# A change to a kernel

A Trainium2 kernel in Tile. Each change is traced through the code before it is run; then its result is given, and at the end why.

## The kernel

This version passes the check below. Parts that the changes do not touch are left out, as marked.

~~~python
from contextlib import ExitStack
import concourse.bass as bass
import concourse.tile as tile
from concourse import mybir
from concourse.masks import make_identity
from concourse._compat import with_exitstack
F32 = mybir.dt.float32
AF = mybir.ActivationFunctionType
ALU = mybir.AluOpType
AX = mybir.AxisListType
DIM, HEADS, HD = 192, 6, 32
C0, C1 = 128, 64
IMG = 56
NTOK = IMG * IMG
WS, SHIFT = 7, 3
NWIN = IMG // WS
N = WS * WS
T = WS * IMG
PW = 64 + N
HALF = IMG // 2
STEPS = NWIN // 2
HID = 4 * DIM
NFC = HID // 128
RED = DIM // 4
NTAP = 4
SCALE = HD ** -0.5
EPS = 1e-5
MASKED = -3.0e38
LAST = IMG - SHIFT
PR = 14
# ... lines 31 to 58 left out
):
    nc = tc.nc
    B = x.shape[0]
    NS = B * STEPS
    ctx.enter_context(nc.allow_non_contiguous_dma(reason="parameters, once"))
    const = ctx.enter_context(tc.tile_pool(name="const", bufs=1))
    xpool = ctx.enter_context(tc.tile_pool(name="xpool", bufs=3))
    work = ctx.enter_context(tc.tile_pool(name="work", bufs=2))
    one = ctx.enter_context(tc.tile_pool(name="one", bufs=1))
    small = ctx.enter_context(tc.tile_pool(name="small", bufs=4))
    psum = ctx.enter_context(tc.tile_pool(name="psum", bufs=1, space=bass.MemoryType.PSUM))
    def bank(name, k):
        return psum.tile([128, 512], F32, tag=f"bank{k}", name=name)
    def banks(name, k):
# ... lines 73 to 271 stand in the diff
        const.tile([128, 2 * HEADS, 64], F32, tag=f"prob{i}", name=f"prob{i}") for i in range(4)
# ... lines 273 to 280 stand in the diff
        return (
            x0[:, 1:, :].rearrange("p (h r) c -> p h r c", h=2)[:, :, s : s + WS, :],
            x1[:, 1 + s : 1 + s + WS, :],
        )
    def flat_of(i):
# ... lines 286 to 292 stand in the diff
        v0, v1 = flat_of(i)
        s0 = one.tile([128, 2, T], F32, tag=f"sq0{side}", name=f"sq0_{key}")
        s1 = one.tile([128, T], F32, tag=f"sq1{side}", name=f"sq1_{key}")
        if engine is nc.scalar:
            nc.scalar.activation(s0, v0, AF.Square)
            nc.scalar.activation(s1, v1, AF.Square)
        else:
            engine.tensor_tensor(s0, v0, v0, ALU.mult)
            engine.tensor_tensor(s1, v1, v1, ALU.mult)
        sqs[key] = s0, s1
    def norm_stats(key, i, side):
        v0, v1 = flat_of(i)
        s0, s1 = sqs.pop(key)
        st = bank(f"st_{key}", side)
# ... lines 307 to 311 left out
                    mm(st[p : p + 32, :T], lhs, rhs, k == 0, k == 1)
        stats[side] = st
    def norm_devs(keys):
        sides = sorted(keys)
        d = one.tile([128, T], F32, tag="dev", name=f"dev_{keys[sides[0]]}")
        mean = {s: slice(s * 64, s * 64 + 64) for s in sides}
        var = {s: slice(64 - s * 64, 128 - s * 64) for s in sides}
        for s in sides:
            nc.scalar.activation(d[var[s]], stats[s][mean[s], :T], AF.Square)
        for s in sides:
            nc.vector.tensor_tensor(d[var[s]], stats[s][var[s], :T], d[var[s]], ALU.subtract)
        p = slice(0, 128) if len(sides) == 2 else var[sides[0]]
        nc.scalar.activation(d[p], d[p], AF.Sqrt, bias=eps_t[p])
        table(AF.Gelu)
# ... lines 326 to 332 stand in the diff
            v = one.tile([128, 2, T], F32, tag=tag, name=f"dv_{keys[side]}")
# ... lines 334 to 343 stand in the diff
        w1_ = win1[:, :, 0:N].rearrange("p w (r c) -> p r w c", c=WS)
        cut = WS - SHIFT
        for ws, cs, at, n in (
            (slice(0, NWIN - 1), slice(0, WS), SHIFT, NWIN - 1),
            (slice(NWIN - 1, NWIN), slice(0, cut), IMG - cut, 1),
            (slice(NWIN - 1, NWIN), slice(cut, WS), 0, 1),
        ):
            m = n * (cs.stop - cs.start)
# ... lines 352 to 358 stand in the diff
                    ALU.mult,
# ... lines 360 to 366 stand in the diff
                    ALU.mult,
                )
    def norm2_scale(i, dv):
        v0, v1 = flat_of(i)
        y0 = one.tile([128, 2, T], F32, tag="yn0", name=f"yn0_{i}")
        y1 = one.tile([128, T], F32, tag="yn1", name=f"yn1_{i}")
        nc.gpsimd.tensor_tensor(y0, v0, dv, ALU.mult)
        for h in range(2):
            p = slice(h * 64, h * 64 + 64)
            nc.gpsimd.tensor_tensor(y1[p], v1[p], dv[p, h], ALU.mult)
        return y0, y1
    def long(dst, w, cols, r0, start):
        for h in range(2):
            mm(dst[h], w[:, 0, cols], r0[h], start, not start)
# ... lines 381 to 384 left out
    def attention_qk(i):
        r0 = [win0[:, h, :, 0:N] for h in range(2)]
        r1 = win1[:, :, 0:N]
        q4 = one.tile([128, 2, T], F32, tag="q4", name=f"q4_{i}")
        q2 = one.tile([128, T], F32, tag="q2", name=f"q2_{i}")
# ... lines 390 to 398 left out
        pk, pq, pe = ps
# ... lines 400 to 409 left out
        for a in range(2):
# ... lines 411 to 413 left out
            for h in range(2):
                p = slice(64 + h * HD, 64 + (h + 1) * HD)
                g = a * 2 + h
                nc.scalar.activation(
# ... lines 418 to 420 left out
                    bias=qkb[p, 2:3],
                )
        return q4, q2
    def attention_v(i):
        pvs = [banks(f"pv_{i}_{blk}", k) for blk, k in ((0, 2), (1, 0))]
        def at(blk, e, h):
# ... lines 427 to 443 left out
        whole(1, False)
        return pvs
    def attention_v_out(pvs):
        for blk, pv in enumerate(pvs):
            src = pv.rearrange("p h (w n) -> p h w n", w=2)[:, :, :, 0:DIM]
            src = src.rearrange("p h w (g j d) -> p h w g j d", j=2, d=HD)
            for s in range(2):
                for j in range(2):
                    for h in range(2):
                        dst = vbd[j * 64 : j * 64 + N, h].rearrange(
                            "p (b w s) g (j d) -> p b w s g j d", b=2, s=2, j=2
                        )[:, blk, :, s, :, j, :]
                        f = src[s * 64 : s * 64 + N, h, :, :, j, :]
                        if j == 0:
# ... lines 458 to 464 stand in the diff
            sc = banks(f"sc_{i}_{wp}", (1, 2, 0, 1)[wp])
            for g in range(3):
                for r in range(2):
                    p = slice(r * 64, r * 64 + 64)
                    for s in range(2):
                        w = wp * 2 + s
                        m = 64 - s * (64 - N)
                        cols = slice(w * N, w * N + m)
                        mm(
                            sc[s * 64 : s * 64 + m, r, g * 2 * N : (g + 1) * 2 * N],
                            q4[p, g, cols] if g < 2 else q2[p, cols],
                            kbd[p, g, w].rearrange("p h t -> p (h t)"),
                            True,
                            True,
# ... lines 479 to 481 left out
            nc.vector.tensor_tensor(e, sc[:PW, :, : HEADS * N], rel, ALU.add)
            es.append(e)
            ehs.append(e.rearrange("p a (h k) -> p (a h) k", k=N))
        def top(wp):
            t = small.tile([PW, 2 * HEADS, 1], F32, tag="top", name=f"top_{i}_{wp}")
            nc.vector.tensor_reduce(t, ehs[wp], AX.X, ALU.max)
            nc.vector.tensor_tensor(
                ehs[wp], ehs[wp], t.broadcast_to([PW, 2 * HEADS, N]), ALU.subtract
            )
            nc.scalar.activation(es[wp], es[wp], AF.Exp)
        def share(wp):
            t = small.tile([PW, 2 * HEADS, 1], F32, tag="tot", name=f"tot_{i}_{wp}")
            nc.vector.tensor_reduce(t, ehs[wp], AX.X, ALU.add)
            nc.vector.reciprocal(t, t)
# ... lines 496 to 512 stand in the diff
            for g in range(3):
                h = a * HEADS + 2 * g
                nc.tensor.transpose(
                    pt[:, a, g * PW : (g + 1) * PW],
                    prob[wp][:PW, h : h + 2, :].rearrange("p h k -> p (h k)"),
                    ident[:PW, :PW],
                )
        prt = one.tile([128, 2, 3 * PW], F32, tag="prt", name=f"prt_{i}_{wp}", bufs=4)
        nc.scalar.copy(prt, pt[:, :, : 3 * PW])
        return prt
    def attention_weigh(po, po1, wp, prt):
        for s in range(2):
            w = wp * 2 + s
            for a, g in ((0, 0), (0, 1), (1, 0), (1, 1), (0, 2), (1, 2)):
                r, k = (g, a) if g < 2 else (a, 2)
                o = po[:, a] if g < 2 else po1
                at = (g if g < 2 else a) * 64
# ... lines 530 to 536 left out
    def attention_values(i, prts):
        po, po1 = banks(f"po_{i}", 0), bank(f"po1_{i}", 1)
        for wp in range(4):
            attention_weigh(po, po1, wp, prts[wp])
        o = one.tile([128, 3, WS, NWIN, WS], F32, tag="o", name=f"o_{i}")
        for k, src in enumerate((po[:, 0], po[:, 1], po1)):
            nc.scalar.copy(
                o[:, k].rearrange("p r w c -> p w r c"),
                src[:, :T].rearrange("p (w r c) -> p w r c", r=WS, c=WS),
            )
        return o.rearrange("p k r w c -> p k (r w c)")
    def project(i, o):
        pp1, pp = bank(f"pp1_{i}", 0), banks(f"pp_{i}", 1)
        for a in range(2):
            mm(pp1[a * 64 : a * 64 + 64, :T], wp0[:, C0:DIM], o[:, a], True, False)
        mm(pp1[:, :T], wp2, o[:, 2], False, True)
        for a in range(2):
            mm(pp[:, a, :T], wp0[:, 0:C0], o[:, a], True, False)
        for a in range(2):
            p = slice(a * 64, a * 64 + 64)
            mm(pp[:, a, :T], wp1[p], o[p, 2], False, True)
        v0, v1 = rows_of(i)
        q1 = pp1[:, :T].rearrange("p (r c) -> p r c", c=IMG)
        q0 = pp[:, :, :T].rearrange("p h (r c) -> p h r c", c=IMG)
# ... lines 561 to 571 stand in the diff
        def cols(f):
            return slice(f * 128, (f + 1) * 128)
        def take(f):
            phs[f] = banks(f"ph_{i}_{f}", (1, 2, 0)[f % 3])
            dsts[f] = [phs[f][:, h, :T] for h in range(2)]
        def gelu(f):
            nc.scalar.activation(hid[:, f], phs[f][:, :, :T], AF.Gelu, bias=f1b[:, f : f + 1])
        for f in range(3):
            take(f)
            long(dsts[f], wf1, cols(f), y0, True)
        for f in range(3):
            short(dsts[f], wf1, cols(f), y1, False)
            gelu(f)
# ... lines 585 to 591 left out
    def mlp_second(i, hid, turn):
        pf1, pf = bank(f"pf1_{i}", 0), banks(f"pf_{i}", 2)
        for f in range(NFC):
            for a in range(2):
                mm(
                    pf1[a * 64 : a * 64 + 64, :T],
                    wf2[:, f, C0:DIM],
                    hid[:, f, a],
                    f == 0,
                    f == NFC - 1,
                )
        for f in range(NFC):
            for a in range(2):
                mm(pf[:, a, :T], wf2[:, f, 0:C0], hid[:, f, a], f == 0, f == NFC - 1)
            if f >= 2:
                turn(f - 2)
        return pf1, pf
    sums = {}
    def mlp_out(i, pf1, pf):
        b, s = divmod(i, STEPS)
        if s == 0:
# ... lines 613 to 622 stand in the diff
        nc.vector.tensor_reduce(pooled, sums.pop(b), AX.X, ALU.add)
        x0, x1 = images[b]
        nc.gpsimd.tensor_copy(x0[:, 0, :], x0[:, IMG, :])
# ... lines 626 to 648 stand in the diff
        y = work.tile([128, PR, IMG], F32, tag="y", name=f"y_{b}_{n}", bufs=3)
        nc.scalar.activation(
# ... lines 651 to 663 stand in the diff
                dst, src, wt[:, kc, t : t + 1], dst, ALU.mult, ALU.add
            )
        tap(0, y[:, :, 1:], up[:, :, : IMG - 1])
        tap(2, y[:, :, : IMG - 1], up[:, :, 1:])
# ... lines 668 to 674 stand in the diff
        if kc:
            halves = [(slice(h * 64, h * 64 + 64), slice(C0, DIM), lo + h * HALF) for h in range(2)]
        for p, c, at in halves:
            k = min(PR, LAST - at)
# ... lines 679 to 686 stand in the diff
        ready = []
        while k and convs and "wt" in convs[0]:
            c = convs[0]
            ready.append((c["b"], c["wt"], c["n"]))
            c["n"] += 1
            k -= 1
# ... lines 693 to 700 stand in the diff
            norm_stats(keys[0], i + 2, 0)
# ... lines 702 to 727 stand in the diff
        table(AF.Sqrt)
        ys = [(*c, conv_begin(*c)) for c in conv_ready(2)]
        prts = []
# ... lines 731 to 741 stand in the diff
            norm_squares(f"1_{i + 3}", i + 3, 0, nc.gpsimd)
        o = attention_values(i, prts) if has(i) else None
        for c in ys:
# ... lines 745 to 762 stand in the diff
    "x",
    "L0_conv_norm1_g",
    "L0_conv_norm1_b",
    "L0_conv_qkv_w",
    "L0_conv_qkv_b",
    "L0_conv_proj_w",
    "L0_conv_proj_b",
    "L0_conv_rel_bias",
    "L0_conv_norm2_g",
    "L0_conv_norm2_b",
    "L0_conv_fc1_w",
    "L0_conv_fc1_b",
    "L0_conv_fc2_w",
# ... lines 776 to 786 left out
def _window_masks():
    import numpy as np
    late = np.arange(WS) >= WS - SHIFT
    ys, xs = np.repeat(late, WS), np.tile(late, WS)
    m = np.zeros((PW, 2, 2, N), np.float32)
    for s in range(2):
        for row in range(2):
            for pair in range(2):
                cut = np.zeros((N, N), bool)
# ... lines 796 to 824 left out
~~~

## The check

Each version is built for the chip and then run in the instruction-level simulator with its race detector on. The run must end, and the outputs must be finite and agree with the reference within bounds. A version can fail by a data race, a semaphore race, a deadlock, NaN or inf, wrong values, a read of memory that it has not written, or a refusal by the build. The simulator fills memory that was never written with NaN and refuses most reads of bytes that still belong to an earlier tile. Tile gives a tile its slot at its first write; tiles of one tag take their slots in the order in which the code first writes them, while other ready work may be reordered; a deadlock over slots is found when the kernel is built.

## Change 1, to the kernel above

~~~diff
--- before.py
+++ after.py
@@ -73,199 +73,87 @@
         return psum.tile([128, 2, 512], F32, tag=f"banks{k}", name=name)
     def mm(dst, lhs, rhs, start, stop):
         nc.tensor.matmul(dst, lhs, rhs, start=start, stop=stop, skip_group_check=True)
-    def load_x(b, queue):
+    def new_x(b):
         t0 = xpool.tile([128, IMG + 1, IMG], F32, tag="x0", name=f"x0_{b}")
         t1 = xpool.tile([128, HALF + 1, IMG], F32, tag="x1", name=f"x1_{b}")
+        return t0, t1
+    def load_x(b, queue):
+        t0, t1 = new_x(b)
         queue.dma_start(t0[:, 1 : 1 + LAST], x[b, 0:C0, SHIFT:IMG])
         queue.dma_start(t0[:, 1 + LAST : 1 + IMG], x[b, 0:C0, 0:SHIFT])
         queue.dma_start(t1[0:64, 1 : 1 + HALF], x[b, C0:DIM, SHIFT : SHIFT + HALF])
         queue.dma_start(t1[64:128, 1 : 1 + LAST - HALF], x[b, C0:DIM, SHIFT + HALF : IMG])
         queue.dma_start(t1[64:128, 1 + LAST - HALF : 1 + HALF], x[b, C0:DIM, 0:SHIFT])
         return t0, t1
-    images = {0: load_x(0, nc.sync)}
-    ident = const.tile([128, 128], F32, tag="ident", name="ident")
-    make_identity(nc, ident)
-    eps_t = const.tile([128, 1], F32, tag="eps", name="eps_t")
-    nc.vector.memset(eps_t, EPS)
-    sel = const.tile([128, 3, 32], F32, tag="sel", name="sel")
-    nc.vector.memset(sel, 0.0)
-    nc.vector.memset(sel[:, 0], 1.0 / DIM)
-    nc.vector.memset(sel[0:64, 1], 1.0 / DIM)
-    nc.vector.memset(sel[64:128, 2], 1.0 / DIM)
-    ones = one.tile([128, 128], F32, tag="e", name="ones", bufs=4)
-    nc.vector.memset(ones, 1.0 / DIM)
-    def column(src, lo, name, n=128):
-        t = const.tile([n, 1], F32, tag=name, name=name)
-        nc.scalar.dma_start(t, src[lo : lo + n].rearrange("(p o) -> p o", o=1))
-        return t
-    def column2(src, name):
-        t = const.tile([128, 1], F32, tag=name, name=name)
+    def load_rows(t0, t1, b, lo, hi, queue):
         for h in range(2):
-            nc.scalar.dma_start(
-                t[h * 64 : h * 64 + 64], src[C0:DIM].rearrange("(p o) -> p o", o=1)
-            )
-        return t
-    def rows2(dst, src):
+            base = h * HALF
+            for a, e, off in (
+                (base + lo, min(base + hi, LAST), SHIFT),
+                (max(base + lo, LAST), base + hi, -LAST),
+            ):
+                if a < e:
+                    queue.dma_start(t0[:, 1 + a : 1 + e], x[b, 0:C0, a + off : e + off])
+                    queue.dma_start(
+                        t1[h * 64 : h * 64 + 64, 1 + a - base : 1 + e - base],
+                        x[b, C0:DIM, a + off : e + off],
+                    )
+    images = {}
+    def rows2(dst, src, queue):
         for h in range(2):
-            nc.scalar.dma_start(dst[h * 64 : h * 64 + 64], src[C0:DIM])
-    g10, g11 = column(norm1_g, 0, "g10"), column2(norm1_g, "g11")
-    be10, be11 = column(norm1_b, 0, "be10"), column2(norm1_b, "be11")
-    g20, g21 = column(norm2_g, 0, "g20"), column2(norm2_g, "g21")
-    be20, be21 = column(norm2_b, 0, "be20"), column2(norm2_b, "be21")
-    f2b0, f2b1 = column(fc2_b, 0, "f2b0"), column2(fc2_b, "f2b1")
-    pb0, pb1 = column(proj_b, 0, "pb0"), column2(proj_b, "pb1")
-    cb0, cb1 = column(conv_bias, 0, "cb0"), column2(conv_bias, "cb1")
-    def fold(raw0, raw1, g0, g1, dst0, dst1, n, name):
-        nc.vector.tensor_scalar(dst0, raw0, g0, None, ALU.mult)
-        nc.vector.tensor_scalar(dst1, raw1, g1, None, ALU.mult)
+            queue.dma_start(dst[h * 64 : h * 64 + 64], src[C0:DIM])
+    def columns(sources, tag, name, queue, k):
+        n = sum(count for _, count in sources)
+        rows = one.tile([n, 256], F32, tag=tag, name=f"{name}_rows")
+        at = 0
+        for src, count in sources:
+            queue.dma_start(rows[at : at + count, 0:DIM], src.rearrange("(r c) -> r c", c=DIM))
+            at += count
+        nc.vector.tensor_copy(rows[:, DIM:256], rows[:, C0:DIM])
+        pt = bank(f"{name}_p", k)
+        for c in range(2):
+            nc.tensor.transpose(
+                pt[:, c * n : (c + 1) * n], rows[:, c * 128 : (c + 1) * 128], ident[:n, :n]
+            )
+        cols = const.tile([128, 2, n], F32, tag=name, name=name)
+        nc.vector.tensor_copy(cols.rearrange("p c n -> p (c n)"), pt[:, 0 : 2 * n])
+        return [(cols[:, 0, r : r + 1], cols[:, 1, r : r + 1]) for r in range(n)]
+    def fold_scale(raw, g, dst):
+        for c in range(2):
+            nc.vector.tensor_scalar(dst[:, c], raw[:, c], g[c], None, ALU.mult)
+    def fold_means(dst, n, name, k):
         half = n // 2
-        pm = banks(f"{name}_m", 0)
+        pm = banks(f"{name}_m", k)
         for c in range(2):
             cs = slice(c * half, (c + 1) * half)
-            mm(pm[:, c, :half], ones, dst0[:, cs], True, False)
-            mm(pm[:, c, :half], ones[0:64], dst1[0:64, cs], False, True)
-        for d in (dst0, dst1):
-            dv = d.rearrange("p (c n) -> p c n", c=2)
-            nc.vector.tensor_tensor(dv, dv, pm[:, :, :half], ALU.subtract)
-    def shift(dst, raw0, raw1, lo, n, be0, be1):
-        mm(dst, raw0[:, lo : lo + n], be0, True, False)
-        mm(dst, raw1[0:64, lo : lo + n], be1[0:64], False, True)
-    raw = one.tile([128, 2, 3 * DIM], F32, tag="hid", name="raw")
-    nc.scalar.dma_start(raw[:, 0], qkv_w[0:C0])
-    rows2(raw[:, 1], qkv_w)
-    eff = one.tile([128, 2, 3 * DIM], F32, tag="kbd", name="eff")
-    fold(raw[:, 0], raw[:, 1], g10, g11, eff[:, 0], eff[:, 1], 3 * DIM, "fq")
+            mm(pm[:, c, :half], ones, dst[:, 0, cs], True, False)
+            mm(pm[:, c, :half], ones[0:64], dst[0:64, 1, cs], False, True)
+        return pm
+    def fold_center(dst, n, pm):
+        for c in range(2):
+            dv = dst[:, c].rearrange("p (c n) -> p c n", c=2)
+            nc.vector.tensor_tensor(dv, dv, pm[:, :, : n // 2], ALU.subtract)
+    def shift(dst, raw, lo, n, be):
+        mm(dst, raw[:, 0, lo : lo + n], be[0], True, False)
+        mm(dst, raw[0:64, 1, lo : lo + n], be[1][0:64], False, True)
+    ident = const.tile([128, 128], F32, tag="ident", name="ident")
+    eps_t = const.tile([128, 1], F32, tag="eps", name="eps_t")
+    junk = const.tile([1, 1], F32, tag="junk", name="junk")
+    sel = const.tile([128, 3, 32], F32, tag="sel", name="sel")
+    ones = const.tile([128, 128], F32, tag="ones", name="ones")
     wqkv = const.tile([128, 2, 3 * DIM], F32, tag="wqkv", name="wqkv")
-    for to, lo, n, s in (
-        (0, 0, 128, SCALE),
-        (128, DIM, 128, 1.0),
-        (256, 128, 64, SCALE),
-        (320, DIM + 128, 64, 1.0),
-        (384, 2 * DIM, DIM, 1.0),
-    ):
-        nc.vector.tensor_scalar(
-            wqkv[:, :, to : to + n], eff[:, :, lo : lo + n], s, None, ALU.mult
-        )
     qkb = const.tile([128, 3], F32, tag="qkb", name="qkb")
-    for dst, at, lo, n in ((0, 0, 0, 128), (1, 0, DIM, 128), (2, 0, 128, 64), (2, 64, DIM + 128, 64)):
-        nc.scalar.dma_start(
-            qkb[at : at + n, dst : dst + 1], qkv_b[lo : lo + n].rearrange("(p o) -> p o", o=1)
-        )
-    pq = bank("qkb_p", 0)
-    shift(pq[:, 0:1], raw[:, 0], raw[:, 1], 0, 128, be10, be11)
-    shift(pq[:, 1:2], raw[:, 0], raw[:, 1], DIM, 128, be10, be11)
-    shift(pq[0:64, 2:3], raw[:, 0], raw[:, 1], 128, 64, be10, be11)
-    shift(pq[64:128, 2:3], raw[:, 0], raw[:, 1], DIM + 128, 64, be10, be11)
-    nc.vector.tensor_tensor(qkb, qkb, pq[:, 0:3], ALU.add)
-    nc.vector.tensor_scalar(qkb[:, 0:1], qkb[:, 0:1], SCALE, None, ALU.mult)
-    nc.vector.tensor_scalar(qkb[0:64, 2:3], qkb[0:64, 2:3], SCALE, None, ALU.mult)
     wp0 = const.tile([128, DIM], F32, tag="wp0", name="wp0")
-    nc.scalar.dma_start(wp0, proj_w[0:C0])
     wp1 = const.tile([128, C0], F32, tag="wp1", name="wp1")
-    rows2(wp1, proj_w[:, 0:C0])
     wp2 = const.tile([128, 128], F32, tag="wp2", name="wp2")
-    nc.vector.memset(wp2, 0.0)
-    for h in range(2):
-        nc.scalar.dma_start(
-            wp2[h * 64 : h * 64 + 64, h * 64 : h * 64 + 64], proj_w[C0:DIM, C0:DIM]
-        )
-    bv0, bv1 = column(qkv_b, 2 * DIM, "bv0"), column(qkv_b, 2 * DIM + 128, "bv1", 64)
-    pv = bank("bv_p", 1)
-    shift(pv[:, 0:1], raw[:, 0], raw[:, 1], 2 * DIM, 128, be10, be11)
-    shift(pv[0:64, 1:2], raw[:, 0], raw[:, 1], 2 * DIM + 128, 64, be10, be11)
-    nc.vector.tensor_tensor(bv0, bv0, pv[:, 0:1], ALU.add)
-    nc.vector.tensor_tensor(bv1, bv1, pv[0:64, 1:2], ALU.add)
-    pv = bank("pb_p", 0)
-    mm(pv[:, 0:1], wp0[:, 0:C0], bv0, True, False)
-    mm(pv[:, 0:1], wp1[0:64], bv1, False, True)
-    for h in range(2):
-        p = slice(h * 64, h * 64 + 64)
-        mm(pv[p, 1:2], wp0[:, C0:DIM], bv0, True, False)
-        mm(pv[p, 1:2], wp2[0:64, 0:64], bv1, False, True)
-    nc.vector.tensor_tensor(pb0, pb0, pv[:, 0:1], ALU.add)
-    nc.vector.tensor_tensor(pb1, pb1, pv[:, 1:2], ALU.add)
-    rawf = one.tile([128, 2, HID], F32, tag="hid", name="rawf")
-    nc.scalar.dma_start(rawf[:, 0], fc1_w[0:C0])
-    rows2(rawf[:, 1], fc1_w)
     wf1 = const.tile([128, 2, HID], F32, tag="wf1", name="wf1")
-    fold(rawf[:, 0], rawf[:, 1], g20, g21, wf1[:, 0], wf1[:, 1], HID, "ff")
     f1b = const.tile([128, NFC], F32, tag="f1b", name="f1b")
-    nc.scalar.dma_start(f1b, fc1_b.rearrange("(f p) -> p f", p=128))
-    pf = bank("f1b_p", 1)
-    for f in range(NFC):
-        shift(pf[:, f : f + 1], rawf[:, 0], rawf[:, 1], f * 128, 128, be20, be21)
-    nc.vector.tensor_tensor(f1b, f1b, pf[:, :NFC], ALU.add)
     wf2 = const.tile([128, NFC, DIM], F32, tag="wf2", name="wf2")
-    nc.scalar.dma_start(wf2, fc2_w.rearrange("(f p) n -> p f n", p=128))
-    rel_r = work.tile([PW, N, HEADS], F32, tag="y", name="rel_r", bufs=3)
-    nc.vector.memset(rel_r, 0.0)
-    mask_t = one.tile([PW, 2, 2, N], F32, tag="prt", name="mask_t", bufs=4)
-    nc.scalar.dma_start(mask_t, win_mask)
-    side = 2 * WS - 1
-    for j in range(2):
-        for yq in range(WS):
-            q = j * 64 + yq * WS
-            nc.sync.dma_start(
-                rel_r[q : q + WS].rearrange("p (y x) h -> p y (x h)", y=WS),
-                bass.AP(
-                    rel_bias.tensor,
-                    yq * side * HEADS,
-                    [[HEADS, WS], [side * HEADS, WS], [1, WS * HEADS]],
-                ),
-            )
     bias_t = const.tile([PW, 2, 2, 2, HEADS * N], F32, tag="bias_t", name="bias_t")
-    rel_hk = rel_r[:, ::-1, :].rearrange("p k h -> p h k")
-    for r in range(2):
-        for e in range(2):
-            for half in range(2):
-                for g in range(3):
-                    h = 2 * half if g < 2 else 4
-                    row_b = g == 1 or (g == 2 and half == 1)
-                    cut = mask_t[:, int(r and row_b), e, :].rearrange("p (o k) -> p o k", o=1)
-                    nc.vector.tensor_tensor(
-                        bias_t[:, r, e, half].rearrange("p (h k) -> p h k", k=N)[:, 2 * g : 2 * g + 2],
-                        rel_hk[:, h : h + 2],
-                        cut.broadcast_to([PW, 2, N]),
-                        ALU.add,
-                    )
-    w1n = one.tile([RED, 3, 64], F32, tag="prt", name="w1n", bufs=4)
-    nc.scalar.dma_start(w1n, w1.rearrange("r (k c) -> r k c", c=64))
-    w1d = one.tile([RED, 2, 64], F32, tag="prt", name="w1d", bufs=4)
-    for h in range(2):
-        nc.vector.tensor_copy(w1d[:, h], w1n[:, 2])
     w1t = const.tile([128, 2, RED], F32, tag="w1t", name="w1t")
-    pt = bank("w1p", 0)
-    nc.tensor.transpose(
-        pt[:, 0:RED], w1n[:, 0:2].rearrange("r k c -> r (k c)"), ident[:RED, :RED]
-    )
-    nc.tensor.transpose(pt[:, 64 : 64 + RED], w1d.rearrange("r k c -> r (k c)"), ident[:RED, :RED])
-    nc.vector.tensor_copy(
-        w1t, pt[:, 0:128].rearrange("p (k r) -> p k r", k=2)[:, :, 0:RED]
-    )
-    w2n = one.tile([128, 2, NTAP, RED], F32, tag="prt", name="w2n", bufs=4)
-    w2v = w2.rearrange("(c t) r -> c t r", t=9)[:, 0:NTAP, :]
+    w2n = const.tile([128, 2, NTAP, RED], F32, tag="w2n", name="w2n")
     b2t = const.tile([128, 2, NTAP], F32, tag="b2t", name="b2t")
-    b2v = b2.rearrange("(c t) -> c t", t=9)[:, 0:NTAP]
-    nc.scalar.dma_start(w2n[:, 0], w2v[0:C0])
-    nc.scalar.dma_start(b2t[:, 0], b2v[0:C0])
-    rows2(w2n[:, 1], w2v)
-    rows2(b2t[:, 1], b2v)
-    w2t = const.tile([RED, 2, NTAP, 128], F32, tag="w2t", name="w2t")
-    for kc in range(2):
-        pt = bank(f"w2p_{kc}", kc)
-        for t in range(NTAP):
-            nc.tensor.transpose(pt[:RED, t * 128 : (t + 1) * 128], w2n[:, kc, t, :], ident)
-        nc.vector.tensor_copy(w2t[:, kc].rearrange("p t c -> p (t c)"), pt[:RED, :])
-    ga, bt = column(gamma, 0, "ga", RED), column(beta, 0, "bt", RED)
-    rm, rv = column(running_mean, 0, "rm", RED), column(running_var, 0, "rv", RED)
-    bn_s = const.tile([RED, 1], F32, tag="bn_s", name="bn_s")
-    bn_b = const.tile([RED, 1], F32, tag="bn_b", name="bn_b")
-    nc.scalar.activation(bn_s, rv, AF.Sqrt, bias=eps_t[:RED])
-    nc.vector.reciprocal(bn_s, bn_s)
-    nc.vector.tensor_tensor(bn_s, bn_s, ga, ALU.mult)
-    nc.vector.tensor_tensor(bn_b, rm, bn_s, ALU.mult)
-    nc.vector.tensor_tensor(bn_b, bt, bn_b, ALU.subtract)
-    nc.vector.tensor_scalar(bn_s, bn_s, 1.0 / NTOK, None, ALU.mult)
+    bn = const.tile([128, 4, RED], F32, tag="bn", name="bn")
     kbd = one.tile([128, 3, NWIN, 2, N], F32, tag="kbd", name="kbd")
     vbd = const.tile([128, 2, NWIN, HEADS // 2, 64], F32, tag="vbd", name="vbd")
     prob = [
@@ -273,8 +161,11 @@
     ]
     win0 = const.tile([128, 2, NWIN, 64], F32, tag="win0", name="win0")
     win1 = const.tile([128, NWIN, 64], F32, tag="win1", name="win1")
-    for t in [kbd, vbd, win0, win1] + prob:
-        nc.gpsimd.memset(t, 0.0)
+    raw_all = one.tile([128, 2, 6 * DIM + HID], F32, tag="hid", name="raw")
+    raw, eff = raw_all[:, :, 0 : 3 * DIM], raw_all[:, :, 3 * DIM : 6 * DIM]
+    rawf = raw_all[:, :, 6 * DIM :]
+    rel_r = work.tile([PW, N, HEADS], F32, tag="y", name="rel_r", bufs=3)
+    mask_t = one.tile([PW, 2, 2, N], F32, tag="prt", name="mask_t", bufs=4)
     def rows_of(i):
         x0, x1 = images[i // STEPS]
         s = (i % STEPS) * WS
@@ -286,7 +177,6 @@
         v0, v1 = rows_of(i)
         return v0.rearrange("p h r c -> p h (r c)"), v1.rearrange("p r c -> p (r c)")
     sqs, stats = {}, {}
-    junk = const.tile([1, 1], F32, tag="junk", name="junk")
     def table(func):
         nc.scalar.activation(junk, eps_t[0:1], func)
     def norm_squares(key, i, side, engine):
@@ -326,7 +216,7 @@
         nc.vector.reciprocal(d[p], d[p])
         stats.clear()
         return d
-    def norm_spread(keys, d):
+    def norm_spread(keys, d, queues=(nc.sync,)):
         out = {}
         for side in sorted(keys, reverse=True):
             tag = ("dv1", "sq01")[side]
@@ -334,10 +224,10 @@
             for h in range(2):
                 at = 64 - side * 64 + h * 32
                 for p in range(0, 128, 32):
-                    nc.sync.dma_start(v[p : p + 32, h], d[at : at + 32])
+                    queues[p // 32 % len(queues)].dma_start(v[p : p + 32, h], d[at : at + 32])
             out[side] = v
         return out
-    def norm1_scale(i, dv):
+    def norm1_scale(i, dv, engine):
         v0, v1 = rows_of(i)
         b4 = dv.rearrange("p h (r c) -> p h r c", c=IMG)
         w0 = win0[:, :, :, 0:N].rearrange("p h w (r c) -> p h r w c", c=WS)
@@ -352,7 +242,7 @@
             def wide(v):
                 return v[..., at : at + m]
             for h in range(2):
-                nc.vector.tensor_tensor(
+                engine.tensor_tensor(
                     w0[:, h, :, ws, cs],
                     wide(v0[:, h]).rearrange("p r (w c) -> p r w c", w=n),
                     wide(b4[:, h]).rearrange("p r (w c) -> p r w c", w=n),
@@ -360,7 +250,7 @@
                 )
             for h in range(2):
                 p = slice(h * 64, h * 64 + 64)
-                nc.vector.tensor_tensor(
+                engine.tensor_tensor(
                     w1_[p, :, ws, cs],
                     wide(v1[p]).rearrange("p r (w c) -> p r w c", w=n),
                     wide(b4[p, h]).rearrange("p r (w c) -> p r w c", w=n),
@@ -458,7 +348,7 @@
                             nc.vector.tensor_copy(dst, f)
                         else:
                             nc.scalar.copy(dst, f)
-    def attention_scores(i, q4, q2):
+    def attention_scores(i, q4, q2, between=None):
         last = i % STEPS == STEPS - 1
         es, ehs = [], []
         def add(wp):
@@ -496,17 +386,27 @@
             nc.gpsimd.tensor_tensor(
                 prob[wp][:PW, :, 0:N], ehs[wp], t.broadcast_to([PW, 2 * HEADS, N]), ALU.mult
             )
-        add(0)
-        add(1)
-        top(0)
-        add(2)
-        top(1)
-        add(3)
-        top(2)
-        share(0)
-        top(3)
-        for wp in range(1, 4):
-            share(wp)
+        if between is None:
+            add(0)
+            top(0)
+            add(1)
+            top(1)
+            share(0)
+            add(2)
+            top(2)
+            share(1)
+            add(3)
+            top(3)
+            share(2)
+        else:
+            for wp in range(4):
+                add(wp)
+            between()
+            top(0)
+            for wp in range(3):
+                top(wp + 1)
+                share(wp)
+        share(3)
     def attention_turn(i, wp):
         pt = banks(f"pt_{i}_{wp}", wp % 2)
         for a in range(2):
@@ -561,11 +461,11 @@
         rolls = ((0, IMG - SHIFT, SHIFT), (IMG - SHIFT, IMG, 0))
         for lo, hi, to in rolls:
             xs = v1[:, :, to : to + hi - lo]
-            nc.vector.scalar_tensor_tensor(xs, q1[:, :, lo:hi], pb1, xs, ALU.add, ALU.add)
+            nc.vector.scalar_tensor_tensor(xs, q1[:, :, lo:hi], pb[1], xs, ALU.add, ALU.add)
         for a in range(2):
             for lo, hi, to in rolls:
                 xs = v0[:, a, :, to : to + hi - lo]
-                nc.vector.scalar_tensor_tensor(xs, q0[:, a, :, lo:hi], pb0, xs, ALU.add, ALU.add)
+                nc.vector.scalar_tensor_tensor(xs, q0[:, a, :, lo:hi], pb[0], xs, ALU.add, ALU.add)
     def mlp_first(i, yn, hid, between):
         y0, y1 = [yn[0][:, h] for h in range(2)], yn[1]
         phs, dsts = {}, {}
@@ -613,10 +513,10 @@
             sums[b] = small.tile([128, 2, STEPS], F32, tag="sums", name=f"sums_{b}")
         v0, v1 = flat_of(i)
         nc.vector.scalar_tensor_tensor(
-            v1, pf1[:, :T], f2b1, v1, ALU.add, ALU.add, accum_out=sums[b][:, 1, s : s + 1]
+            v1, pf1[:, :T], f2b[1], v1, ALU.add, ALU.add, accum_out=sums[b][:, 1, s : s + 1]
         )
         nc.vector.scalar_tensor_tensor(
-            v0, pf[:, :, :T], f2b0, v0, ALU.add, ALU.add, accum_out=sums[b][:, 0, s : s + 1]
+            v0, pf[:, :, :T], f2b[0], v0, ALU.add, ALU.add, accum_out=sums[b][:, 0, s : s + 1]
         )
     def taps_pool(b):
         pooled = small.tile([128, 2, 1], F32, tag="pooled", name=f"pooled_{b}")
@@ -626,23 +526,27 @@
         nc.vector.tensor_copy(x1[0:64, 0, :], x1[64:128, HALF, :])
         nc.vector.tensor_copy(x1[64:128, 0, :], x1[0:64, HALF, :])
         return pooled
-    def taps_first(b, pooled):
+    def taps(b, pooled):
         pt = bank(f"t_{b}", 1)
         for kc in range(2):
-            mm(pt[:RED, 0:1], w1t[:, kc, :], pooled[:, kc, :], kc == 0, kc == 1)
-        tt = small.tile([RED, 1], F32, tag="tt", name=f"tt_{b}")
-        nc.scalar.activation(tt, pt[:RED, 0:1], AF.Relu, bias=bn_b, scale=bn_s)
-        return tt
-    def taps_second(b, tt):
-        pw = bank(f"w_{b}", 1)
-        for kc in range(2):
-            for t in range(NTAP):
-                c = kc * NTAP + t
-                mm(pw[:, c : c + 1], w2t[:, kc, t, :], tt, True, True)
+            mm(pt[:, 0:RED], pooled[:, kc].broadcast_to([128, 128]), w1t[:, kc], kc == 0, kc == 1)
+        tt = small.tile([128, 1, RED], F32, tag="tt", name=f"tt_{b}", bufs=1)
+        nc.vector.tensor_tensor(tt[:, 0], pt[:, 0:RED], bn[:, 0], ALU.mult)
+        nc.vector.tensor_tensor(tt[:, 0], tt[:, 0], bn[:, 1], ALU.add)
+        tw = small.tile([128, 2 * NTAP, RED], F32, tag="tw", name=f"tw_{b}", bufs=1)
+        nc.vector.scalar_tensor_tensor(
+            tw,
+            tt.broadcast_to([128, 2 * NTAP, RED]),
+            0.0,
+            w2n.rearrange("p k t r -> p (k t) r"),
+            ALU.max,
+            ALU.mult,
+        )
         wt = small.tile([128, 2, NTAP], F32, tag="wt", name=f"wt_{b}")
-        nc.vector.tensor_tensor(
-            wt, pw[:, : 2 * NTAP].rearrange("p (k t) -> p k t", t=NTAP), b2t, ALU.add
-        )
+        nc.vector.tensor_reduce(
+            wt.rearrange("p k (t o) -> p (k t) o", o=1), tw, AX.X, ALU.add
+        )
+        nc.vector.tensor_tensor(wt, wt, b2t, ALU.add)
         return wt
     def conv_begin(b, wt, n):
         kc, lo = (0, n * PR) if n < 4 else (1, (n - 4) * PR)
@@ -651,13 +555,13 @@
             y,
             images[b][kc][:, lo : lo + PR],
             AF.Identity,
-            bias=(cb0, cb1)[kc],
+            bias=cb[kc],
             scale=wt[:, kc, 1:2],
         )
         return y
     def conv_rest(b, wt, n, y):
         kc, lo = (0, n * PR) if n < 4 else (1, (n - 4) * PR)
-        xk, cb = images[b][kc], (cb0, cb1)[kc]
+        xk, cbk = images[b][kc], cb[kc]
         up, cur = xk[:, lo : lo + PR], xk[:, lo + 1 : lo + 1 + PR]
         def tap(t, dst, src):
             nc.vector.scalar_tensor_tensor(
@@ -668,7 +572,7 @@
         if n in (3, 5):
             p = slice(0, 128) if kc == 0 else slice(64, 128)
             nc.vector.tensor_copy(
-                y[p, LAST - 3 * PR, :], cb[p].broadcast_to([p.stop - p.start, IMG])
+                y[p, LAST - 3 * PR, :], cbk[p].broadcast_to([p.stop - p.start, IMG])
             )
         tap(3, y[:, :, 1:], cur[:, :, : IMG - 1])
         halves = [(slice(0, 128), slice(0, C0), lo)]
@@ -679,8 +583,8 @@
             nc.sync.dma_start(out[b, c, at + SHIFT : at + SHIFT + k], y[p, 0:k])
             if k < PR:
                 nc.sync.dma_start(out[b, c, 0 : PR - k], y[p, k:PR])
+    ctx.enter_context(tc.manual_schedule())
     yns, convs, qs, dvs = {}, [], {}, {}
-    ctx.enter_context(tc.manual_schedule())
     def has(i):
         return 0 <= i < NS
     def conv_ready(k):
@@ -693,8 +597,7 @@
             if c["n"] == 6:
                 convs.pop(0)
         return ready
-    norm_squares("1_0", 0, 0, nc.gpsimd)
-    for i in range(-2, NS + 2):
+    def stats_of(i):
         keys = {}
         if has(i + 2):
             keys[0] = f"1_{i + 2}"
@@ -702,26 +605,204 @@
         if has(i - 1):
             keys[1] = f"2_{i - 1}"
             norm_stats(keys[1], i - 1, 1)
+        return keys
+    def tail_of(i, o):
+        if o is not None:
+            project(i, o)
+            norm_squares(f"2_{i}", i, 1, nc.scalar)
+        if has(i + 1):
+            attention_v_out(attention_v(i + 1))
+    make_identity(nc, ident)
+    nc.vector.memset(eps_t, EPS)
+    nc.vector.memset(sel, 0.0)
+    nc.vector.memset(sel[:, 0], 1.0 / DIM)
+    nc.vector.memset(sel[0:64, 1], 1.0 / DIM)
+    nc.vector.memset(sel[64:128, 2], 1.0 / DIM)
+    nc.vector.memset(ones, 1.0 / DIM)
+    nc.vector.memset(rel_r, 0.0)
+    nc.vector.memset(wp2, 0.0)
+    images[0] = new_x(0)
+    load_rows(*images[0], 0, 0, WS, nc.sync)
+    nc.scalar.dma_start(raw[:, 0], qkv_w[0:C0])
+    rows2(raw[:, 1], qkv_w, nc.scalar)
+    g1, be1, bq, bk, bv = columns(
+        ((norm1_g, 1), (norm1_b, 1), (qkv_b, 3)), "q2", "cols1", nc.scalar, 0
+    )
+    load_rows(*images[0], 0, WS, 2 * WS, nc.sync)
+    load_rows(*images[0], 0, 2 * WS, HALF, nc.sync)
+    nc.sync.dma_start(mask_t, win_mask)
+    side = 2 * WS - 1
+    for j in range(2):
+        for yq in range(WS):
+            q = j * 64 + yq * WS
+            nc.sync.dma_start(
+                rel_r[q : q + WS].rearrange("p (y x) h -> p y (x h)", y=WS),
+                bass.AP(
+                    rel_bias.tensor,
+                    yq * side * HEADS,
+                    [[HEADS, WS], [side * HEADS, WS], [1, WS * HEADS]],
+                ),
+            )
+    nc.gpsimd.memset(win0, 0.0)
+    nc.gpsimd.memset(win1, 0.0)
+    norm_squares("1_0", 0, 0, nc.gpsimd)
+    fold_scale(raw, g1, eff)
+    keys = stats_of(-2)
+    pm = fold_means(eff, 3 * DIM, "fq", 0)
+    dvs.update(norm_spread(keys, norm_devs(keys), (nc.sync, nc.scalar)))
+    norm_squares("1_1", 1, 0, nc.gpsimd)
+    fold_center(eff, 3 * DIM, pm)
+    for to, lo, n, s in (
+        (0, 0, 128, SCALE),
+        (128, DIM, 128, 1.0),
+        (256, 128, 64, SCALE),
+        (320, DIM + 128, 64, 1.0),
+        (384, 2 * DIM, DIM, 1.0),
+    ):
+        nc.vector.tensor_scalar(
+            wqkv[:, :, to : to + n], eff[:, :, lo : lo + n], s, None, ALU.mult
+        )
+    pq = bank("qkb_p", 1)
+    for c, at, lo, n, be, bias in (
+        (0, 0, 0, 128, be1, bq[0]),
+        (1, 0, DIM, 128, be1, bk[0]),
+        (2, 0, 128, 64, be1, bq[1]),
+        (2, 64, DIM + 128, 64, be1, bk[1]),
+    ):
+        p = slice(at, at + n)
+        shift(pq[p, c : c + 1], raw, lo, n, be)
+        nc.vector.tensor_tensor(qkb[p, c : c + 1], bias[p], pq[p, c : c + 1], ALU.add)
+    nc.vector.tensor_scalar(qkb[:, 0:1], qkb[:, 0:1], SCALE, None, ALU.mult)
+    nc.vector.tensor_scalar(qkb[0:64, 2:3], qkb[0:64, 2:3], SCALE, None, ALU.mult)
+    for t in [kbd, vbd] + prob:
+        nc.gpsimd.memset(t, 0.0)
+    keys = stats_of(-1)
+    dev = norm_devs(keys)
+    norm1_scale(0, dvs.pop(0), nc.vector)
+    dvs.update(norm_spread(keys, dev))
+    norm_squares("1_2", 2, 0, nc.gpsimd)
+    qs[0] = attention_qk(0)
+    images[1] = load_x(1, nc.sync)
+    nc.gpsimd.dma_start(wp0, proj_w[0:C0])
+    rows2(wp1, proj_w[:, 0:C0], nc.gpsimd)
+    for h in range(2):
+        p = slice(h * 64, h * 64 + 64)
+        nc.gpsimd.dma_start(wp2[p, p], proj_w[C0:DIM, C0:DIM])
+    nc.gpsimd.dma_start(rawf[:, 0], fc1_w[0:C0])
+    rows2(rawf[:, 1], fc1_w, nc.gpsimd)
+    rel_hk = rel_r[:, ::-1, :].rearrange("p k h -> p h k")
+    for r in range(2):
+        for e in range(2):
+            for half in range(2):
+                for g in range(3):
+                    h = 2 * half if g < 2 else 4
+                    row_b = g == 1 or (g == 2 and half == 1)
+                    cut = mask_t[:, int(r and row_b), e, :].rearrange("p (o k) -> p o k", o=1)
+                    nc.vector.tensor_tensor(
+                        bias_t[:, r, e, half].rearrange("p (h k) -> p h k", k=N)[
+                            :, 2 * g : 2 * g + 2
+                        ],
+                        rel_hk[:, h : h + 2],
+                        cut.broadcast_to([PW, 2, N]),
+                        ALU.add,
+                    )
+    tail_of(-1, None)
+    g2, be2, f2b, pb, cb = columns(
+        ((norm2_g, 1), (norm2_b, 1), (fc2_b, 1), (proj_b, 1), (conv_bias, 1)),
+        "sq11",
+        "cols2",
+        nc.gpsimd,
+        0,
+    )
+    nc.gpsimd.dma_start(f1b, fc1_b.rearrange("(f p) -> p f", p=128))
+    nc.gpsimd.dma_start(wf2, fc2_w.rearrange("(f p) n -> p f n", p=128))
+    def proj_bias():
+        pv = bank("bv_p", 1)
+        for c, n in ((0, 128), (1, 64)):
+            shift(pv[0:n, c : c + 1], raw, 2 * DIM + c * 128, n, be1)
+            nc.vector.tensor_tensor(bv[c][0:n], bv[c][0:n], pv[0:n, c : c + 1], ALU.add)
+        pv = bank("pb_p", 0)
+        mm(pv[:, 0:1], wp0[:, 0:C0], bv[0], True, False)
+        mm(pv[:, 0:1], wp1[0:64], bv[1][0:64], False, True)
+        for h in range(2):
+            p = slice(h * 64, h * 64 + 64)
+            mm(pv[p, 1:2], wp0[:, C0:DIM], bv[0], True, False)
+            mm(pv[p, 1:2], wp2[0:64, 0:64], bv[1][0:64], False, True)
+        for c in range(2):
+            nc.vector.tensor_tensor(pb[c], pb[c], pv[:, c : c + 1], ALU.add)
+    def mlp_weights():
+        fold_scale(rawf, g2, wf1)
+        pm = fold_means(wf1, HID, "ff", 2)
+        pf = bank("f1b_p", 1)
+        for f in range(NFC):
+            shift(pf[:, f : f + 1], rawf, f * 128, 128, be2)
+        fold_center(wf1, HID, pm)
+        nc.vector.tensor_tensor(f1b, f1b, pf[:, :NFC], ALU.add)
+    def taps_weights():
+        w1n = one.tile([RED, 3, 64], F32, tag="prt", name="w1n", bufs=4)
+        nc.gpsimd.dma_start(w1n, w1.rearrange("r (k c) -> r k c", c=64))
+        w1d = one.tile([RED, 2, 64], F32, tag="prt", name="w1d", bufs=4)
+        for h in range(2):
+            nc.vector.tensor_copy(w1d[:, h], w1n[:, 2])
+        pt = bank("w1p", 0)
+        nc.tensor.transpose(
+            pt[:, 0:RED], w1n[:, 0:2].rearrange("r k c -> r (k c)"), ident[:RED, :RED]
+        )
+        nc.tensor.transpose(
+            pt[:, 64 : 64 + RED], w1d.rearrange("r k c -> r (k c)"), ident[:RED, :RED]
+        )
+        nc.vector.tensor_copy(
+            w1t, pt[:, 0:128].rearrange("p (k r) -> p k r", k=2)[:, :, 0:RED]
+        )
+        w2v = w2.rearrange("(c t) r -> c t r", t=9)[:, 0:NTAP, :]
+        b2v = b2.rearrange("(c t) -> c t", t=9)[:, 0:NTAP]
+        nc.gpsimd.dma_start(w2n[:, 0], w2v[0:C0])
+        nc.gpsimd.dma_start(b2t[:, 0], b2v[0:C0])
+        rows2(w2n[:, 1], w2v, nc.gpsimd)
+        rows2(b2t[:, 1], b2v, nc.gpsimd)
+        for k, v in enumerate((running_var, running_mean, gamma, beta)):
+            nc.gpsimd.dma_start(
+                bn[:, k], v.rearrange("(o r) -> o r", o=1).broadcast_to([128, RED])
+            )
+        s, m, g, b = (bn[:, k] for k in range(4))
+        nc.scalar.activation(s, s, AF.Sqrt, bias=eps_t)
+        nc.vector.reciprocal(s, s)
+        nc.vector.tensor_tensor(s, s, g, ALU.mult)
+        nc.vector.tensor_tensor(m, m, s, ALU.mult)
+        nc.vector.tensor_tensor(m, b, m, ALU.subtract)
+        nc.vector.tensor_scalar(s, s, 1.0 / NTOK, None, ALU.mult)
+    for i, extra in ((0, (proj_bias, mlp_weights)), (1, (taps_weights,))):
+        attention_scores(
+            i, *qs.pop(i), lambda: norm1_scale(i + 1, dvs.pop(0), nc.gpsimd)
+        )
+        qs[i + 1] = attention_qk(i + 1)
+        for e in extra:
+            e()
+        keys = stats_of(i)
+        dev = norm_devs(keys)
+        dvs.update(norm_spread(keys, dev))
+        prts = [attention_turn(i, wp) for wp in range(4)]
+        if 1 in keys:
+            yns[i - 1] = norm2_scale(i - 1, dvs.pop(1))
+        norm_squares(f"1_{i + 3}", i + 3, 0, nc.gpsimd)
+        tail_of(i, attention_values(i, prts))
+    for i in range(2, NS + 2):
+        keys = stats_of(i)
         dev = norm_devs(keys) if keys else None
         if has(i + 1):
-            norm1_scale(i + 1, dvs.pop(0))
+            norm1_scale(i + 1, dvs.pop(0), nc.vector)
         if keys:
             dvs.update(norm_spread(keys, dev))
-        if (i + 3) % STEPS == 0 and 0 < (i + 3) // STEPS < B:
+        if (i + 3) % STEPS == 0 and (i + 3) // STEPS < B:
             b = (i + 3) // STEPS
             images[b] = load_x(b, nc.sync)
-        taps = convs[-1] if convs and "pooled" in convs[-1] else None
         def between():
-            if taps:
-                taps["tt"] = taps_first(taps["b"], taps.pop("pooled"))
             for b, wt, n in conv_ready(1):
                 conv_rest(b, wt, n, conv_begin(b, wt, n))
-        hid = None
-        if has(i - 2):
-            hid = one.tile([128, NFC, 2, T], F32, tag="hid", name=f"hid_{i - 2}")
-            mlp_first(i - 2, yns.pop(i - 2), hid, between)
-        else:
-            between()
+            if convs and "pooled" in convs[-1]:
+                convs[-1]["wt"] = taps(convs[-1]["b"], convs[-1].pop("pooled"))
+        hid = one.tile([128, NFC, 2, T], F32, tag="hid", name=f"hid_{i - 2}")
+        mlp_first(i - 2, yns.pop(i - 2), hid, between)
         if has(i):
             table(AF.Exp)
             attention_scores(i, *qs.pop(i))
@@ -731,11 +812,7 @@
         def turn(wp):
             if has(i):
                 prts.append(attention_turn(i, wp))
-        if hid is not None:
-            mlp_out(i - 2, *mlp_second(i - 2, hid, turn))
-        else:
-            for wp in range(4):
-                turn(wp)
+        mlp_out(i - 2, *mlp_second(i - 2, hid, turn))
         if 1 in keys:
             yns[i - 1] = norm2_scale(i - 1, dvs.pop(1))
         if has(i + 3):
@@ -745,18 +822,12 @@
             conv_rest(*c)
         if has(i + 1):
             qs[i + 1] = attention_qk(i + 1)
-        if taps:
-            taps["wt"] = taps_second(taps["b"], taps.pop("tt"))
-        if o is not None:
-            project(i, o)
-            norm_squares(f"2_{i}", i, 1, nc.scalar)
-        if has(i + 1):
-            attention_v_out(attention_v(i + 1))
-        if has(i - 2) and (i - 2) % STEPS == STEPS - 1:
+        tail_of(i, o)
+        if (i - 2) % STEPS == STEPS - 1:
             b = (i - 2) // STEPS
             convs.append({"b": b, "n": 0, "pooled": taps_pool(b)})
     c = convs.pop()
-    wt = taps_second(c["b"], taps_first(c["b"], c["pooled"]))
+    wt = taps(c["b"], c["pooled"])
     for n in range(6):
         conv_rest(c["b"], wt, n, conv_begin(c["b"], wt, n))
 _INS = [
~~~

### Trace

1. Hunks in order.
 - Setup: `column`/`fold` helpers replaced by `new_x`, `load_rows`, `columns`, `fold_scale`, `fold_means`, `fold_center`; raw weights share `raw_all` (tag "hid"); `ones`, `w2n`, `bn` become const; `w2t` goes.
 - `norm_spread` takes queues; `norm1_scale` takes an engine.
 - `attention_scores`: new add/top/share order, optional `between`.
 - `pb`, `f2b`, `cb` become pairs of column slices.
 - `taps_first`/`taps_second` merge into `taps`, using bank1 and the tags "tt" and "tw".
 - `manual_schedule` now covers the setup; trips -2 to 1 are written out by hand.

2. `load_rows`, last call lo=14, hi=28. For h=1, base=28, the pieces are (42, 53, +3) and (53, 56, -53). The second writes `t0[:, 54:57]` and `t1[64:128, 26:29]` from x rows 0..2, as `load_x` does. First call, h=0: t0 rows 1..7 from x 3..9; h=1: t0 rows 29..35. `norm_squares("1_0", ...)` reads rows 1..7 and 29..35 for s=0, all loaded. The three calls cover 0..28 in each half.

3. `columns`: rows is [5,256]. DMA fills 0:192 and the copy puts 128:192 into 192:256, so every byte the transposes read is written. Column pair c=0 is channels 0..127; c=1 is channels 128..191 twice. The reshaped `qkv_b` gives q, k, v rows. `bk[1][64:128]` is k channels 128..191, which `qkb[64:128, 2]` needs. Operands there all start at partition 64. `ident` is made earlier in the code.

4. Weight fold. `raw_all` holds 576 + 576 + 768 = 1920 columns: 2*1920*4 = 15360 B, below hid's 6*2*392*4 = 18816 B. `fold_means` halves are 288 and 384 columns, inside 512. `shift` reads unscaled `raw`/`rawf` with `be`, as before; its last slice of `raw`, 384+128 to 576, ends at the array's end. `proj_bias` alternates matmul and vector add on columns 0 and 1 of one bank. Does the second `start` damage column 0? The Trainium skill's PSUM page says first_mm clears bits, not data, and column 0's group is complete by then; Tile orders the two engines on that bank.

5. Slots under written order: does any tile wait for a release that comes later?
 - "q2": cols1 rows end at their transposes, before `attention_qk(0)`. "sq11": cols2 rows end before `tail_of(0)`.
 - "hid": last raw reads are in trip 0's extras; `hid_0` is first written at i=2.
 - "prt", 4 slots: mask_t, then prt_0_0..3; the fourth needs mask_t's slot, whose readers (the bias_t loop) come earlier. w1n and w1d follow `attention_values(0)`.
 - "dv1": `norm1_scale(0)` precedes the second spread; in trip 0 `between` consumes chunk 1 before chunk 2 is spread.
 - "sq00": 1_1, 1_2, 1_3 are each written after the preceding stats pop. "sq01": 2_0 is read in `stats_of(1)`, then the spread, then `norm2_scale(0)`, then 2_1.
 - PSUM: "fq" in banks0 lives until `fold_center` with no other banks0 write between; "ff" in banks2 likewise. st_1_0 in bank0 is read by `norm_devs` before bank0 is reused.
 The printed tags give no cycle.

6. Window reuse. `norm1_scale(1)` on gpsimd overwrites win0 inside `attention_scores(0)`. Are readers of chunk 0 finished? `attention_qk(0)` and `attention_v(0)` in `tail_of(-1)` are both earlier in code, so Tile has a WAR edge. Trip 1: qk(1) and v(1) both belong to trip 0. Trip 2: qk(2) is in trip 1 and v(2) in `tail_of(1)`, before `norm1_scale(3)`. All operands are SBUF, so gpsimd may take them.

7. Handoff to the loop at i=2: dvs[0] is chunk 3, qs[2] exists, yns[0] comes from trip 1, sqs has 1_4 and 2_1. `images[1]` is loaded in setup, so chunk 4's squares have data. The first in-loop load is i=5, image 2. Image 3 at i=9 needs image 0's slot: its pool ends i=5, taps at i=6, bands 2 at i=6, 3 at i=7, 1 at i=8. Closed. B must be at least 2; the shape is not printed, but the hand-written trips assume it.

8. `attention_scores` with `between`: four adds, with sc tags 1,2,0,1; the fourth waits only for add(0)'s read. The old order also held all four e tiles. Each share follows its own top, and share(3) ends both branches.

9. `taps`. Matmul: lhsT is `pooled[:, kc]` broadcast to [128,128], rhs [128,48], so every output partition holds the same 48 sums. Does a zero free step hurt the stationary operand? The Trainium skill's SBUF page describes later dims as element steps along the partition; dim 0 still steps one row, so no printed rule bars it. bn order is var, mean, gamma, beta: s = gamma/sqrt(var+eps), m = beta - mean*s, then s/NTOK, the same affine as before. ReLU is the max with 0.0, multiplied by w2n [128,8,48]; the reduce gives [128,8,1] into wt, then b2t is added. w2n[:,1] and b2t[:,1] get both halves from `rows2`. No second input comes from PSUM: pt is paired with bn in SBUF.

10. Conv order. wt now appears in `between`, after `conv_ready(1)`, so bands begin with the same trip's `conv_ready(2)`. After the loop only the last image remains, with its pooled entry. `cbk` avoids making `cb` local in `conv_rest`; `pb`, `f2b`, `cb` are bound before any call reads them.

11. Space in bytes per partition. const: about 61528. xpool: 3*(12768+6496) = 57792. y: 9408. one: 9408+18816+9408+10848+4704 plus five of 3136 and five of 1568 = 76704. small: about 2400 with tw 1536 and tt 192. Total is near 207832 against about 208 KiB, with e taken as 2352 B times 4 since its line is left out. New tiles (512+1536+768+80+1536+192 = 4624) are offset by w2t's 4096 and about 22 dropped columns. It fits, narrowly.

12. First writes: vbd, kbd and prob memsets precede `attention_qk(0)` and `attention_v_out`; win memsets precede `norm1_scale(0)`; rel_r and wp2 memsets precede their DMAs; wp2 is loaded before `proj_bias`, and f1b and wf2 before i=2.

13. Weighing: no step ends in a fault. The riskiest new access is gpsimd overwriting win0 in `between`, closed by `attention_v_out(attention_v(i + 1))` standing earlier in `tail_of`. Residual doubt lies in the broadcast stationary operand and the narrow space. The forecast is a pass.

Verdict before the run: it passes the check (chance of passing: 79 in 100).

### Result

The version passed the check. It also gave the right result on a Trainium2 chip.

## Why change 1 passed

A near version deadlocked:

~~~text
DeadlockException: Deadlock detected!
Tile e_0_3_442 (needed by I-443, InstTensorTensor from kernel.py::372) is waiting for a slot of tag 'e' of pool 'one' (bufs=4); all of that tag's slots are held by e_0_0_397, e_0_1_412, e_0_2_427, ones_77.
Tile pq_1_491 (needed by I-495, InstMatmult from kernel.py::75) is waiting for a slot of tag 'banks1' of pool 'psum' (bufs=1); all of that tag's slots are held by sc_0_3_429.
If the tiles on a line above must be live at the same time, raise bufs= for their tag or give some of them another tag.
  line 892, in kernel: with _tile.TileContext(nc) as tc:
~~~

From that version to this one:

~~~diff
--- before.py
+++ after.py
@@ -141,5 +141,5 @@
     junk = const.tile([1, 1], F32, tag="junk", name="junk")
     sel = const.tile([128, 3, 32], F32, tag="sel", name="sel")
-    ones = one.tile([128, 128], F32, tag="e", name="ones", bufs=4)
+    ones = const.tile([128, 128], F32, tag="ones", name="ones")
     wqkv = const.tile([128, 2, 3 * DIM], F32, tag="wqkv", name="wqkv")
     qkb = const.tile([128, 3], F32, tag="qkb", name="qkb")
~~~

The place that could most easily have broken is the slot of `ones` in trip 0. With `between` given, `for wp in range(4):` / `add(wp)` writes four "e" tiles before any `share` frees one, and tag "e" has four slots. `ones` is still needed afterwards: `mlp_weights`, run by `for e in extra:`, calls `fold_means(wf1, HID, "ff", 2)`, whose matmuls read `ones`. The line that keeps it right is `ones = const.tile([128, 128], F32, tag="ones", name="ones")`.

The near version differs only there, keeping `ones` under "e" with bufs=4. Its message shows e_0_3_442 waiting while e_0_0, e_0_1, e_0_2 and ones_77 hold every slot. sc_0_3_429 (tag banks1, from `(1, 2, 0, 1)[wp]`) therefore cannot be drained by its add, and pq_1_491, for `attention_qk(1)`, waits for banks1. The `ones` matmuls are written after `attention_qk(1)`; that they queue behind it under `manual_schedule` is likely, not named by the message.

The kernel before the change also had `ones` under "e", but both `fold` calls stood in setup, before any `attention_scores`.

The deciding rule, from the message and the code: a slot is free only after its tile's last use, and when all of a tag's slots are held, the last use of at least one holder must not stand behind the waiting tile, by its data, by a slot or by the order that `manual_schedule` fixes.

The trace in hindsight. The deciding place was not reached. Step 5 walks the slots of "q2", "hid", "prt" and others but not "e"; step 8 counts four "e" tiles without setting `ones`, read later in `mlp_weights`, beside them. Step 1 only lists `ones` as const. The forecast rests on other checks, such as the window reuse in step 6.



Step 11 assumed the size of "e", whose allocation is left out, and step 7 assumed B at least 2. The result settles that the space fits and that the broadcast stationary operand of step 9 builds and gives right values, on the chip as well.

To carry over. When setup work is moved between hand-ordered trips, check each setup tile that shares a tag with working tiles: find its last reader in the new order and count the slots of that tag before that reader.
